# A change to a kernel

A Trainium2 kernel in Tile. Each change is traced through the code before it is run; then its result is given, and at the end why.

## The inputs

The reference program's inputs, by name, type and shape:

~~~text
L0_attn_inputs: float32 [8, 1024, 128]
L0_attn_ln_gamma: float32 [128]
L0_attn_ln_beta: float32 [128]
L0_attn_Wq: float32 [16, 16]
L0_attn_bq: float32 [16]
L0_attn_Wk: float32 [16, 16]
L0_attn_bk: float32 [16]
L0_attn_Wv: float32 [16, 16]
L0_attn_bv: float32 [16]
L0_attn_Wp: float32 [16, 16]
L0_attn_u_bias: float32 [8, 16]
L0_attn_v_bias: float32 [8, 16]
L0_attn_Wo: float32 [128, 128]
L0_attn_bo: float32 [128]
L0_ffn_Wr1: float32 [128, 64]
L0_ffn_br1: float32 [64]
L0_ffn_ln_scale: float32 [64]
L0_ffn_ln_bias: float32 [64]
L0_ffn_Wr2: float32 [64, 8]
L0_ffn_br2: float32 [8]
L0_ffn_W1: float32 [8, 128, 1024]
L0_ffn_b1: float32 [8, 1024]
L0_ffn_W2: float32 [8, 512, 128]
L0_ffn_b2: float32 [8, 128]
~~~

## The kernel

This version passes the check below. Parts that the changes do not touch are left out, as marked.

~~~python
import math
from contextlib import ExitStack
import numpy as np
import concourse.bass as bass
import concourse.bass_types as bass_types
import concourse.tile as tile
from concourse import mybir
from concourse.masks import make_identity
from concourse._compat import with_exitstack
F32 = mybir.dt.float32
BF16 = mybir.dt.bfloat16
I32 = mybir.dt.int32
AF = mybir.ActivationFunctionType
ALU = mybir.AluOpType
AX = mybir.AxisListType
PSUM = bass.MemoryType.PSUM
P = 128
NB, S, D = 8, 1024, 128
H, DH = 8, 16
HG = 4
NG = H // HG
NT = S // P
NTT = NB * NT
QB = 512
NQ = S // QB
TQ = QB // P
NE, FF = 8, 512
NFC = FF // P
DR = 64
BT = 256
HB = BT // P
WBUFS, XBUFS = 4, 7
NPAIR = 2 * NB * S
NBLK = NPAIR // BT + NE - 1
NB_A = NB - 2
# ... lines 36 to 38 left out
REG = NB * S + BT
KB = NB * S // BT
XW = D + 2
WW = 2 * FF + NFC * D + 2 * NFC + 1
SCALE = 1.0 / math.sqrt(D)
BIG = -1.0e30
PBUFS = 3
NRT = 2 * NT
ROUTES = {1: 0, 3: NRT, 5: 2 * NRT, 7: 3 * NRT}
C_PPAD, C_RPAD = 0, 256
C_BM, C_ONE, C_BLK = 768, 776, 777
C_END = 905
def _constants():
# ... lines 52 to 88 left out
    rev = np.tile(NE - np.arange(NE), (P, 1))
# ... lines 90 to 111 left out
def kernel_body(ctx: ExitStack, tc: tile.TileContext, a: dict, out: bass.AP):
# ... lines 113 to 115 left out
    keep = ctx.enter_context(tc.tile_pool(name="keep", bufs=1))
    dram = ctx.enter_context(tc.tile_pool(name="dram", bufs=1, space=bass.MemoryType.DRAM))
    xs = dram.tile([NE * REG + BT, XW], F32, name="xs")
    ys = dram.tile([NPAIR + NB2 * BT, D], F32, name="ys")
    xall = keep.tile([P, NTT, D], F32, name="xall")
    nc.sync.dma_start(xall[:, 0:NT, :], x_v[:, 0:NT, :])
    ident = keep.tile([P, P], F32, name="ident")
    make_identity(nc, ident)
    ones = keep.tile([P, P], F32, name="ones")
    nc.gpsimd.memset(ones, 1.0)
    wr1_sb = keep.tile([P, DR], F32, name="wr1_sb")
    wr2_sb = keep.tile([DR, NE], F32, name="wr2_sb")
    wr2h = keep.tile([DR, NE], F32, name="wr2h")
    lns = keep.tile([DR, 2], F32, name="lns")
    lt = keep.tile([P, P], F32, name="lt")
    rev = keep.tile([P, NE], F32, name="rev")
    rows_bc = keep.tile([P, DR + NE + D], F32, name="rows_bc")
    mv1 = keep.tile([P, NTT, 2], F32, name="mv1")
    mv2 = keep.tile([P, NTT, 2], F32, name="mv2")
    r1 = keep.tile([P, NTT], F32, name="r1")
    offs = keep.tile([P, NE], F32, name="offs")
    dsts = keep.tile([P, NTT, 2], I32, name="dsts")
    zero = keep.tile([P, HB * XW], F32, name="zero")
    onesb = keep.tile([P, P], BF16, name="onesb")
    nc.vector.memset(onesb, 1.0)
    ltb = keep.tile([P, P], BF16, name="ltb")
    wo_p = keep.tile([P, D], F32, name="wo_p")
    rxs = [keep.tile([P, QB], F32, name=f"rx{g}") for g in range(NG)]
    brow = keep.tile([P, 2, NBLK], I32, name="brow")
    yoff = keep.tile([P, NB2, HB], I32, name="yoff")
    base = keep.tile([P, 2, NE], F32, name="base")
    rem_a = keep.tile([P, NE], F32, name="rem_a")
    rk = ctx.enter_context(tc.tile_pool(name="rk", bufs=1))
    rk3 = ctx.enter_context(tc.tile_pool(name="rk3", bufs=3))
    inv = dram.tile([2, P, TQ * HG], F32, name="inv")
    rk2 = ctx.enter_context(tc.tile_pool(name="rk2", bufs=2))
    ps_ms = ctx.enter_context(tc.tile_pool(name="ps_ms", bufs=1, space=PSUM))
    def bank(name):
        return ps_ms.tile([P, QB], F32, name=name, tag="ms")
    outbox, sent, fetched, tails = [], [], [], []
    def apart(these, earlier):
        for i in these:
            for j in earlier:
                tc.declare_no_dep(i, j, reason="other rows")
    def late_scatter(scatter, k, n):
        ins = scatter(k, n).ins
        apart([ins], fetched + tails)
        sent.append(ins)
    def rsqrt(pool, r, var, eps, use=""):
        n = var.shape[1]
        v = pool.tile([P, NRT], F32, name="rs_v", tag=f"rs_v{use}")[:, 0:n]
        s = pool.tile([P, NRT], F32, name="rs_s", tag=f"rs_s{use}")[:, 0:n]
        nc.vector.tensor_scalar(v, var, float(eps), None, ALU.add)
        nc.vector.tensor_scalar(s.bitcast(I32), v.bitcast(I32), 1, None, ALU.logical_shift_right)
        yield -1
        nc.vector.tensor_scalar(r.bitcast(I32), s.bitcast(I32), -1.0, 1597463007.0, ALU.mult, ALU.add)
        yield -1
        for _ in range(3):
            nc.vector.tensor_tensor(s, r, r, ALU.mult)
            nc.vector.scalar_tensor_tensor(s, s, -0.5, v, ALU.mult, ALU.mult)
            yield -1
            nc.vector.scalar_tensor_tensor(r, s, 1.5, r, ALU.add, ALU.mult)
            yield -1
    def moments(pool, mv, src, n):
        st = pool.tile([P, 6], F32, name=f"st_{n}", tag="bnst")
        nc.vector.bn_stats(st, src)
        nc.vector.bn_aggr(mv[:, n, :], st)
    def col(mv, k):
        return mv[:, :, k:k + 1].rearrange("p n o -> p (n o)")
    xs_v = bass_types.dram_disjoint_views(xs, 2 * NTT)
# ... lines 186 to 188 left out
    with ExitStack() as at:
        apk = at.enter_context(tc.tile_pool(name="apk", bufs=2))
        acst = at.enter_context(tc.tile_pool(name="acst", bufs=1))
        sct = [at.enter_context(tc.tile_pool(name=f"ps_s{k}", bufs=1, space=PSUM)) for k in range(6)]
        ps_av = at.enter_context(tc.tile_pool(name="ps_av", bufs=1, space=PSUM))
        gb = acst.tile([P, 2], F32, name="gb")
        blk = acst.tile([P, P], F32, name="blk")
        nc.scalar.dma_start(blk, a["cst"][:, C_BLK:C_BLK + P])
        kus = [acst.tile([P, S], F32, name=f"ku{g}") for g in range(NG)]
        kls = [acst.tile([P, S + 1], F32, name=f"kl{g}") for g in range(NG)]
        for t in kls:
            nc.vector.memset(t[:, S:S + 1], 0.0)
        identb = acst.tile([P, P], BF16, name="identb")
        make_identity(nc, identb)
        mu = acst.tile([P, P + 1], BF16, name="mu")
# ... lines 204 to 206 left out
        wide = acst.tile([P, (2 * TQ - 1) * P], F32, name="wide")
# ... lines 208 to 212 left out
        blkb = acst.tile([P, P], BF16, name="blkb")
# ... lines 214 to 216 left out
        spl = [acst.tile([P, TQ, P], BF16, name=f"spl{k}") for k in range(2)]
        for t in spl:
            nc.vector.memset(t, 0.0)
        wv_p = acst.tile([P, HG, NG, DH], F32, name="wv_p")
        bv = acst.tile([P, 1], F32, name="bv")
        halfs = acst.tile([P, NG], F32, name="halfs")
        vas = [acst.tile([P, NT, HG, 3, DH], F32, name=f"va{k}") for k in range(2)]
# ... lines 224 to 227 left out
        wc = [acst.tile([P, 2, P], F32, name=f"wc{g}") for g in range(NG)]
        bias = [acst.tile([P, 2], F32, name=f"bias{g}") for g in range(NG)]
        with tc.tile_pool(name="setup", bufs=1) as sp:
            cst = sp.tile([P, C_BLK], F32, name="cst")
            nc.scalar.dma_start(cst, a["cst"][:, 0:C_BLK])
            small = sp.tile([DH, 4, DH], F32, name="small")
            for i, n in enumerate(("Wq", "Wk", "Wv", "Wp")):
                nc.scalar.dma_start(small[:, i, :], a[n])
            sb = sp.tile([DH, 3], F32, name="sb")
            for i, n in enumerate(("bq", "bk", "bv")):
                nc.scalar.dma_start(sb[:, i:i + 1], a[n].rearrange("(p o) -> p o", o=1))
            rep = sp.tile([DH, P], F32, name="rep")
            nc.scalar.dma_start(rep, a["rep"])
            uv = sp.tile([P, 2], F32, name="uv")
# ... lines 242 to 245 left out
            row = sp.tile([1, DR + NE + D], F32, name="row")
# ... lines 247 to 271 left out
            rp = sp.tile([P, 67], F32, name="rp")
# ... lines 273 to 279 left out
            def blocks(dst, i, h0, n):
                nc.vector.tensor_tensor(
                    dst,
                    rp[:, DH * i:DH * i + DH].unsqueeze(1).to_broadcast([P, n, DH]),
                    cst[:, C_BM + h0:C_BM + h0 + n].unsqueeze(2).to_broadcast([P, n, DH]),
                    ALU.mult,
                )
            wq_p = [sp.tile([P, HG, 32], F32, name=f"wq_p{g}") for g in range(NG)]
            wk_p = [sp.tile([P, HG, 32], F32, name=f"wk_p{g}") for g in range(NG)]
# ... lines 289 to 293 left out
            wq_b = sp.tile([P, H, DH], F32, name="wq_b")
            blocks(wq_b, 0, 0, H)
            wp_b = sp.tile([P, H, DH], F32, name="wp_b")
# ... lines 297 to 299 left out
            wqT = sp.tile([P, P], F32, name="wqT")
            nc.vector.tensor_copy(wqT, pt[:, 0:P])
            bcol = sp.tile([P, 2], F32, name="bcol")
            nc.vector.tensor_tensor(bcol, uv, rp[:, 64:65].to_broadcast([P, 2]), ALU.add)
            for g in range(NG):
# ... lines 305 to 308 left out
                gm = sp.tile([P, 2, P], F32, name=f"gm{g}")
# ... lines 310 to 320 left out
        ap1 = at.enter_context(tc.tile_pool(name="ap1", bufs=1))
        ap2 = at.enter_context(tc.tile_pool(name="ap2", bufs=2))
        app = at.enter_context(tc.tile_pool(name="app", bufs=PBUFS))
        blocks_ = [(b, g, qc) for b in range(NB) for g in range(NG) for qc in range(NQ)]
        units = [_units(qc) for qc in range(NQ)]
        NU = len(units[0])
        a_units = [("own", TQ - 1)] + [("oth", t) for t in range(TQ)] + [("dia", 0)] + [("own", t) for t in range(TQ - 1)]
        def flat(t):
            return t.rearrange("p j c -> p (j c)")
        def prepare(b):
            sl = slice(b * NT, (b + 1) * NT)
            for n in range(b * NT, (b + 1) * NT):
                moments(rk, mv1, xall[:, n, :], n)
                if n % 2:
                    yield
            var, var2 = col(mv1, 1)[:, sl], rk.tile([P, NT], F32, name=f"var2{b}", tag="var2")
            rb = rk.tile([P, NT], F32, name=f"rb{b}", tag="rb")
            yield from rsqrt(rk, r1[:, sl], var, 1e-5, "p")
            nc.vector.tensor_tensor(var2, r1[:, sl], r1[:, sl], ALU.mult)
            nc.vector.tensor_tensor(var2, var2, var, ALU.mult)
            yield
            yield from rsqrt(rk, rb, var2, 1e-5, "p")
            nc.vector.tensor_tensor(r1[:, sl], r1[:, sl], rb, ALU.mult)
            xn = ap1.tile([P, NT, D], F32, name=f"xn{b}", tag="xn")
            nc.gpsimd.tensor_tensor(xn, xall[:, sl, :], col(mv1, 0)[:, sl].unsqueeze(2).to_broadcast([P, NT, D]), ALU.subtract)
            nc.gpsimd.tensor_tensor(xn, xn, r1[:, sl].unsqueeze(2).to_broadcast([P, NT, D]), ALU.mult)
            yield
            nc.gpsimd.tensor_tensor(xall[:, sl, :], xall[:, sl, :], rows_bc[:, DR + NE:].unsqueeze(1).to_broadcast([P, NT, D]), ALU.add)
            xts[b] = xt = ap1.tile([P, S], F32, name=f"xT{b}", tag="xT")
# ... lines 350 to 356 left out
        def spare(name):
            return ap2.tile([P, 2, TQ, P], F32, name=name, tag="up")[:, 0].rearrange("p t c -> p (t c)")
        def keys(b, g, s):
            u, xt, kl, ku, bs = f"{b}_{g}", xts[b], kls[g], kus[g], bias[g]
            tbs = []
            for hf in range(NQ):
                tb = apk.tile([P, 2, QB], F32, name=f"tb{u}_{hf}", tag="tb")
                nc.sync.dma_start(tb, a["tab"][g][:, :, hf * QB:hf * QB + QB])
                tbs.append(tb)
            yield 8
            z = apk.tile([P, S + 1], F32, name=f"z{u}", tag="z")
            zu = apk.tile([P, S], F32, name=f"zu{u}", tag="zu")
            kt = ap1.tile([P, S], F32, name=f"kt{u}", tag="kt")
            s.update(zs=(z, zu), ks=(kl, ku))
            nc.vector.memset(z[:, S:S + 1], 0.0)
            yield
            for hf in range(NQ):
                c, tb = slice(hf * QB, hf * QB + QB), tbs[hf]
                for k, t in enumerate((z, kt)):
                    yield 0
                    pq = bank(f"pq{u}_{hf}_{k}")
                    nc.tensor.matmul(pq, lhsT=wc[g][:, k, :], rhs=xt[:, c], start=True, stop=True)
                    nc.vector.scalar_tensor_tensor(t[:, c], pq, bs[:, k:k + 1], tb[:, k, :], ALU.add, ALU.mult)
                    yield
                zs = spare(f"zs{u}_{hf}")
                nc.gpsimd.tensor_scalar(zs, kt[:, c], halfs[:, 1:2], None, ALU.mult)
                nc.gpsimd.tensor_tensor(z[:, c], z[:, c], zs, ALU.add)
            for j in range(HG):
                r, e = 32 * j, 32 * j + DH
                nc.sync.dma_start(kl[r:e, 0:S], kt[r:e, :])
                nc.sync.dma_start(ku[r:e, :], kt[r:e, :])
                nc.sync.dma_start(zu[r:e, :], z[r:e, 0:S])
                nc.sync.dma_start(zu[e:r + 32, :], z[e:r + 32, 1:S + 1])
            yield
        def values(b):
            xt, va = xts[b], vas[b % 2]
            vt = ap2.tile([P, S + 1], F32, name=f"vt{b}", tag="vt")
            for g in range(NG):
                state[b, g].update(vt=vt, va=va[:, :, :, g:g + 2, :])
            nc.vector.memset(vt[:, S:S + 1], 0.0)
            for hf in range(NQ):
                c = slice(hf * QB, hf * QB + QB)
                yield 0
                pv = bank(f"pv{b}_{hf}")
                nc.tensor.matmul(pv, lhsT=wv_p.rearrange("p j g d -> p (j g d)"), rhs=xt[:, c], start=True, stop=True)
                nc.scalar.activation(vt[:, c], pv, AF.Identity, bias=bv)
                yield
            for hf in range(NQ):
                yield 0
                pt = bank(f"vt{b}_{hf}")
                for n in range(TQ):
                    k = hf * QB + n * P
                    nc.tensor.transpose(pt[:, n * P:(n + 1) * P], vt[:, k:k + P], ident)
                to = va[:, hf * TQ:(hf + 1) * TQ].rearrange("p n j o d -> p (n j) o d")
                pt_ = pt.rearrange("p (m g d) -> p m g d", g=NG, d=DH)
                for g in range(NG):
                    nc.scalar.copy(to[:, :, 2 * g, :], pt_[:, :, g, :])
                yield
        def band(n):
            b, g, qc = blocks_[n]
            s, q0 = state[b, g], qc * QB
            pd = ap1.tile([P, QB], F32, name=f"pd{n}", tag="pd")
# ... lines 419 to 425 left out
            bs = ap3.tile([P, QB], F32, name=f"bs{n}", tag="bs")
# ... lines 427 to 435 left out
        def scores(k):
            return sct[k].tile([P, QB], F32, name=f"sc{k}", tag=f"sc{k}")
        def pieces_a(n, k):
            qc = blocks_[n][2]
            q0, o0 = qc * QB, (1 - qc) * QB
            kind, t = a_units[k]
            if kind == "dia":
                return [(1, q0 + t * P, q0 + t * P, P, t * P) for t in range(TQ)]
            if kind == "oth":
                return [(1 - qc, q0 + t * P, o0, QB, 0)]
            w = (t + 1) * P
            return [(0, q0 + t * P, q0, w, 0)] + ([(1, q0 + t * P, q0 + w, QB - w, w)] if t < TQ - 1 else [])
        def pieces_b(n, k):
            qc = blocks_[n][2]
            return [(up, kt * P, qc * QB + c0, c1 - c0, c0) for up, kt, c0, c1 in units[qc][k][0]]
# ... lines 451 to 466 left out
        def open_a(n, k):
            kind, t = a_units[k]
            return (kind, blocks_[n][2], t) == ("oth", 0, TQ - 1)
        def greatest(n, k, js, ps):
# ... lines 471 to 475 left out
            for j, p in zip(js, ps):
                if kind == "oth":
                    nc.vector.tensor_reduce(oth[:, t, j:j + 1], p, AX.X, ALU.max)
                else:
                    m0 = (TQ - 1 - t) * P
                    jk = ap1.tile([P, QB], F32, name=f"jk{n}_{k}_{j}", tag="jk")
                    nc.vector.tensor_tensor_reduce(jk, p, wide[:, m0:m0 + QB], 1.0, 3.0 * BIG,
                                                   ALU.add, ALU.max, own[:, t, j:j + 1])
        def copy_up(n, js, i, p, up):
            nc.scalar.copy(up[:, i].rearrange("p t c -> p (t c)"), p)
        def diagonal(n, js, up):
            nc.gpsimd.affine_select(out=up, in_=up, compare_op=ALU.is_ge, fill=BIG, base=-2,
                                    pattern=[[0, len(js)], [0, TQ], [1, P]], channel_multiplier=-1)
            yield
            nc.vector.tensor_reduce(mx[n][:, 3].rearrange("p t j -> p j t")[:, js[0]:js[0] + len(js), :], up, AX.X, ALU.max)
            yield
        def lower(n, j, p, first):
            r = slice(32 * j, 32 * j + 32)
            nc.tensor.matmul(p, lhsT=onesb[r, :], rhs=mts[n][r, :], start=first, stop=not first)
        def power(n, k, js, ps, between):
            if (n, k) not in pxs:
                pxs[n, k] = app.tile([P, HG, QB], F32, name=f"px{n}_{k}", tag="px")
            for j, p in zip(js, ps):
                nc.scalar.activation(pxs[n, k][:, j, :], p, AF.Exp)
                if between:
                    between.pop(0)()
        def cut(n, k):
            px = pxs[n, k]
            for up, c, lo, hi in units[blocks_[n][2]][k][1]:
                w = px[:, :, lo:hi]
                if up == 2:
                    nc.gpsimd.memset(px[0:1, :, lo:hi], 0.0)
                elif up:
                    nc.gpsimd.affine_select(out=w, in_=w, compare_op=ALU.is_ge, fill=0.0, base=c - P - 2 - lo,
                                            pattern=[[0, HG], [-1, hi - lo]], channel_multiplier=1)
                else:
                    nc.gpsimd.affine_select(out=w, in_=w, compare_op=ALU.is_ge, fill=0.0, base=0,
                                            pattern=[[0, HG], [1, hi - lo]], channel_multiplier=-1)
        def shifts(n):
            sp_ = spl[n % 2].rearrange("p t (j x) -> p t j x", x=32)
            most = ap2.tile([P, TQ, HG], F32, name=f"most{n}", tag="most")
# ... lines 517 to 525 left out
            pt = ps_ms.tile([P, QB], BF16, name=f"mt{n}", tag="ms")
            for t in range(TQ):
                nc.tensor.transpose(pt[:, t * P:(t + 1) * P], spl[n % 2][:, t, :], identb)
            mts[n] = ap3.tile([P, QB], BF16, name=f"mT{n}", tag="mT")
            nc.scalar.copy(mts[n], pt)
            yield
        def weigh(n, k, split):
            b, g, qc = blocks_[n]
            va, px = state[b, g]["va"], pxs.pop((n, k))
            if k == 0:
                avs[n] = ps_av.tile([P, QB], F32, name=f"av{n}", tag="av")
# ... lines 537 to 545 left out
        def beside(n):
# ... lines 547 to 551 left out
            eb = ap1.tile([P, QB], F32, name=f"eb{n}", tag="eb")
# ... lines 553 to 559 left out
        def close(n):
            b, g, qc = blocks_[n]
            cx = rk3.tile([P, QB], F32, name=f"cx{n}", tag="cx")
            nc.vector.tensor_tensor(cx, avs.pop(n), ebs.pop(n), ALU.add)
            sm = rk2.tile([P, TQ * HG], F32, name=f"sm{n}", tag="sm")
# ... lines 565 to 568 left out
            rd = rk2.tile([P, TQ * HG], F32, name=f"rd{n}", tag="rd")
# ... lines 570 to 598 left out
        def small(name, shape, u, dt=F32):
            return rk.tile([P] + shape, dt, name=f"{name}{u}", tag=name)
        def route(t0, late):
            u, sl, nt = f"{t0}", slice(t0, t0 + NRT), NRT
            quads = [range(k, k + TQ) for k in range(0, nt, TQ)]
            n_q = len(quads)
            w = [P, TQ, D]
            wh = [P, TQ, DR]
            rw = small("rw", [nt, XW], u)
            r2 = small("r2", [nt], u)
            yield from rsqrt(rk, r2, col(mv2, 1)[:, sl], 1e-5)
            def rows(q):
                qs = slice(t0 + q[0], t0 + q[-1] + 1)
                xn = rw[:, q[0]:q[-1] + 1, 0:D]
                nc.gpsimd.tensor_tensor(xn, xall[:, qs, :], col(mv2, 0)[:, qs].unsqueeze(2).to_broadcast(w), ALU.subtract)
                nc.gpsimd.tensor_tensor(xn, xn, r2[:, q[0]:q[-1] + 1].unsqueeze(2).to_broadcast(w), ALU.mult)
            hs = small("hs", [nt, DR], u)
            mvh = small("mvh", [nt, 2], u)
            xlTs, hTs, ths = {}, {}, {}
            def turned(q):
                pt = bank(f"yt{u}_{q[0]}")
                for i, n in enumerate(q):
                    nc.tensor.transpose(pt[:, i * P:(i + 1) * P], rw[:, n, 0:D], ident)
                xlTs[q] = rk2.tile([P, QB], F32, name=f"xlT{u}_{q[0]}", tag="xlT")
                nc.scalar.copy(xlTs[q], pt)
            def narrowed(q):
                ph = bank(f"ph{u}_{q[0]}")[:, 0:TQ * DR].rearrange("p (n k) -> p n k", k=DR)
                xlT = xlTs.pop(q)
                for i in range(TQ):
                    nc.tensor.matmul(ph[:, i, :], lhsT=xlT[:, i * P:(i + 1) * P], rhs=wr1_sb, start=True, stop=True)
                nc.vector.tensor_tensor(hs[:, q[0]:q[-1] + 1, :], ph, rows_bc[:, 0:DR].unsqueeze(1).to_broadcast(wh), ALU.add)
            rows(quads[0])
            yield
            rows(quads[1])
            yield
            for i in range(n_q + 2):
                if i < n_q:
                    yield 0
                    turned(quads[i])
                    if i + 2 < n_q:
                        rows(quads[i + 2])
                if i >= 2:
                    for n in quads[i - 2][0:2]:
                        moments(rk2, mvh, hs[:, n, :], n)
                yield
                if 1 <= i <= n_q:
                    yield 0
                    narrowed(quads[i - 1])
                if i >= 2:
                    for n in quads[i - 2][2:4]:
                        moments(rk2, mvh, hs[:, n, :], n)
                yield
            rh = small("rh", [nt], u)
            yield from rsqrt(rk, rh, col(mvh, 1), 1e-6)
            lg = small("lg", [nt, NE], u)
            def scaled(q):
                hq = hs[:, q[0]:q[-1] + 1, :]
                nc.gpsimd.tensor_tensor(hq, hq, col(mvh, 0)[:, q[0]:q[-1] + 1].unsqueeze(2).to_broadcast(wh), ALU.subtract)
                nc.gpsimd.tensor_tensor(hq, hq, rh[:, q[0]:q[-1] + 1].unsqueeze(2).to_broadcast(wh), ALU.mult)
            def turned2(q):
                pt = bank(f"ht{u}_{q[0]}")[0:DR, :]
                for i, n in enumerate(q):
                    nc.tensor.transpose(pt[:, i * P:(i + 1) * P], hs[:, n, :], ident)
                hTs[q] = hT = rk2.tile([DR, QB], F32, name=f"hT{u}_{q[0]}", tag="hT")
                if late:
                    nc.scalar.activation(hT, pt, AF.Gelu_apprx_tanh, bias=lns[:, 1:2], scale=lns[:, 0:1])
                    return
                nc.scalar.activation(hT, pt, AF.Identity, bias=lns[:, 1:2], scale=lns[:, 0:1])
                ths[q] = th = rk.tile([DR, QB], F32, name=f"th{u}_{q[0]}", tag="th")
                nc.gpsimd.tensor_tensor(th, hT, hT, ALU.mult)
                nc.gpsimd.tensor_scalar(th, th, 0.044715, 1.0, ALU.mult, ALU.add)
                nc.gpsimd.tensor_tensor(th, th, hT, ALU.mult)
            def logits(q):
                pl = bank(f"pl{u}_{q[0]}")[:, 0:TQ * NE].rearrange("p (n k) -> p n k", k=NE)
                hT = hTs.pop(q)
                for i in range(TQ):
                    nc.tensor.matmul(pl[:, i, :], lhsT=hT[:, i * P:(i + 1) * P], rhs=wr2_sb if late else wr2h, start=True, stop=True)
                nc.vector.tensor_tensor(lg[:, q[0]:q[-1] + 1, :], pl, rows_bc[:, DR:DR + NE].unsqueeze(1).to_broadcast([P, TQ, NE]), ALU.add)
            scaled(quads[0])
            yield
            for i in range(n_q + 2 - late):
                if i < n_q:
                    yield 0
                    turned2(quads[i])
                    if i + 1 < n_q:
                        scaled(quads[i + 1])
                if not late and 1 <= i <= n_q:
                    q = quads[i - 1]
                    nc.vector.scalar_tensor_tensor(hTs[q], ths.pop(q), 1.0, hTs[q], ALU.add, ALU.mult)
                yield
                k = i - 1
                if 0 <= k < n_q:
                    yield 0
                    logits(quads[k])
                if not late and i < n_q:
                    q = quads[i]
                    nc.scalar.activation(ths[q], ths[q], AF.Tanh, scale=0.7978845608028654)
                yield
            def over(t):
                return t.unsqueeze(2).to_broadcast([P, nt, NE])
            ex, tt = small("ex", [nt, NE], u), small("tt", [nt, NE], u)
            ss = [small(f"s{k}", [nt, NE], u) for k in range(2)]
# ... lines 701 to 707 left out
            def first(sel, src, m):
                nc.vector.tensor_reduce(m, src, AX.X, ALU.max)
                nc.vector.tensor_tensor(tt, src, over(m), ALU.is_equal)
                yield
                nc.vector.tensor_tensor(tt, tt, rev.unsqueeze(1).to_broadcast([P, nt, NE]), ALU.mult)
                nc.vector.tensor_reduce(top, tt, AX.X, ALU.max)
                yield
                nc.vector.tensor_tensor(sel, tt, over(top), ALU.is_equal)
                yield
# ... lines 717 to 741 left out
            for k in range(2):
# ... lines 743 to 746 left out
                nc.vector.tensor_copy(slot[:, :, k], top)
            def labels(k):
                nc.gpsimd.tensor_copy(rw[:, :, D:D + 1], ms[k].unsqueeze(2))
                nc.gpsimd.tensor_copy(rw[:, :, D + 1:XW].bitcast(I32), dsts[:, sl, k:k + 1])
            def scatter(k, n):
                return nc.gpsimd.indirect_dma_start(
                    xs_v[2 * (t0 + n) + k], bass.IndirectOffsetOnAxis(ap=slot[:, n, k:k + 1], axis=0), rw[:, n, :], None)
            if late:
                for k in range(2):
                    outbox.append(lambda k=k: labels(k))
                    outbox.extend(lambda k=k, n=n: late_scatter(scatter, k, n) for n in range(nt))
                return
            for k in range(2):
                labels(k)
                yield
                for n in range(nt):
                    scatter(k, n)
                    if n % 2:
                        yield
                if k == 0:
                    for _ in range(3):
                        yield
        def flat_of(tag, name, nb, m):
            t = rk2.tile([P, QB], F32, name=f"{tag}{name}", tag="xlT")
            return t[:, 0:nb * m].rearrange("p (i e) -> p i e", e=m)
        def blocks_of(nb, n, name):
# ... lines 773 to 776 left out
            yield
            nc.vector.tensor_scalar(tri, tri, 0.0, None, ALU.is_ge)
            nc.vector.tensor_tensor(tri, tri, n.unsqueeze(1).to_broadcast([P, m, m]), ALU.mult)
            yield
            ends = small(f"ends{name}", [m], "")
# ... lines 782 to 796 left out
        def tab(name, pattern, base=0, chan=0):
            t = rk.tile([P] + [c for _, c in pattern], F32, name=name, tag=name)
            nc.gpsimd.iota(t, pattern=pattern, base=base, channel_multiplier=chan, allow_small_or_imprecise_dtypes=True)
            return t
        def count(n, c, op, first):
            m = c.shape[1]
            st = rk2.tile([P, QB], F32, name=f"st{first}", tag="xlT")[:, 0:m * KB].rearrange("p (e k) -> p e k", k=KB)
            nc.gpsimd.iota(st, pattern=[[0, m], [BT, KB]], base=first * BT, channel_multiplier=0, allow_small_or_imprecise_dtypes=True)
            yield
            nc.vector.tensor_tensor(st, c.unsqueeze(2).to_broadcast([P, m, KB]), st, op)
            yield
            nc.vector.tensor_reduce(n, st, AX.X, ALU.add)
            yield
# ... lines 810 to 888 left out
        cxs, xts, state, bands, mx, mts, pxs, avs, ebs = {}, {}, {}, {}, {}, {}, {}, {}, {}
        groups = [(b, g) for b in range(NB) for g in range(NG)]
        ap3 = at.enter_context(tc.tile_pool(name="ap3", bufs=2))
        LAG_B, LAG_W = NU + 2, NU + 4
        total = len(blocks_) * NU
        last = total + LAG_W
        never = 2 * last
        side = []
        def add(slot, due, gap, make, *args):
            side.append((2 * slot, due, gap, make, args))
        for m, (b, g) in enumerate(groups):
            state[b, g] = {}
            t0 = 2 * NU * m
            if m > 0:
                if g == 0:
                    add(t0 - 3 * NU - 3, t0 - 9, 1, prepare, b)
                add(t0 - NU - 1, t0 - 2, 1, keys, b, g, state[b, g])
                if g == 0:
                    add(t0 - NU + 7, t0 + 6, 1, values, b)
        for n in range(len(blocks_)):
            t0 = NU * n
            add(t0 + 2, t0 + 6, 3, band, n)
            add(t0 + LAG_B + 2, t0 + LAG_B + 8, 1, beside, n)
        def run(gen):
            for _ in gen:
                pass
        with tc.manual_schedule():
            run(prepare(0))
            run(keys(0, 0, state[0, 0]))
            run(values(0))
            side.sort(key=lambda e: e[0])
            live, routes = [], []
            def aside(h, sparing):
                if routes and not any(e["due"] == never for e in live):
                    live.append(dict(due=never, next=h + 1, gap=1, gate=False, steps=routes.pop(0)))
                while side and side[0][0] <= h:
                    _, due, gap, make, args = side.pop(0)
                    live.append(dict(due=due, next=h, gap=gap, gate=False, steps=make(*args)))
                used = False
                more = 0 if h < 2 * (NU * 4 * NB_A) else 1 if h < 2 * total and not sparing else 3 if h >= 2 * total else 0
                waiting = sum(e["gate"] and e["next"] <= h for e in live)
                for e in sorted(live, key=lambda e: e["due"]):
                    while e["next"] <= h:
                        if e["gate"]:
                            if used or (sparing and waiting < 2 and h // 2 < e["due"] < never):
                                break
                            used, e["gate"] = True, False
                        did = next(e["steps"], "end")
                        if did is None and e["due"] == never and more > 0:
                            more -= 1
                            continue
                        if did == "end":
                            live.remove(e)
                            break
                        if did == 0:
                            e["gate"] = True
                        else:
                            e["next"] = h + (abs(did) if isinstance(did, int) else e["gap"])
            def now(t, lag):
                return divmod(t - lag, NU) if lag <= t < total + lag else None
            free, soon = [0, 1], [2, 3, 4, 5]
            begun = {}
            for t in range(last):
                ua, ub = now(t, 0), now(t, LAG_B)
                if ua and ua[1] == 0:
                    mx[ua[0]] = ap2.tile([P, 4, TQ, HG], F32, name=f"mx{ua[0]}", tag="mx")
                for half in range(2):
# ... lines 956 to 977 left out
                    if ua and a_units[ua[1]][0] == "dia":
                        up = ap2.tile([P, 2, TQ, P], F32, name=f"up{ua[0]}_{half}", tag="up")
# ... lines 980 to 995 left out
                    elif w:
                        run(av)
                        if w[1] == NU - 1:
                            cl = close(w[0])
                            next(cl)
                            live.append(dict(due=t + 8, next=2 * t + 3, gap=2 if t < last - NU else 1, gate=False, steps=cl))
                    if half == 1 and ua and ua[1] == NU - 1:
                        sh = shifts(ua[0])
                        next(sh)
                        live.append(dict(due=0, next=2 * t + 4, gap=1, gate=False, steps=sh))
                    aside(2 * t + half, half == 0)
            late = [e["steps"] for e in sorted(live, key=lambda e: e["due"])]
            assert not side and all(e["due"] < never for e in live)
    ys_v = bass_types.dram_disjoint_views(ys, NBLK * HB)
    wp = ctx.enter_context(tc.tile_pool(name="wp", bufs=WBUFS))
    xp = ctx.enter_context(tc.tile_pool(name="xp", bufs=XBUFS))
    f2 = ctx.enter_context(tc.tile_pool(name="f2", bufs=2))
    f3 = ctx.enter_context(tc.tile_pool(name="f3", bufs=3))
    f5 = ctx.enter_context(tc.tile_pool(name="f5", bufs=5))
    ps_h = ctx.enter_context(tc.tile_pool(name="ps_h", bufs=4, space=PSUM))
    ps_x = ctx.enter_context(tc.tile_pool(name="ps_x", bufs=1, space=PSUM))
    ps_y = ctx.enter_context(tc.tile_pool(name="ps_y", bufs=1, space=PSUM))
    ps_t = ctx.enter_context(tc.tile_pool(name="ps_t", bufs=1, space=PSUM))
    def fetch(to, src, k, i, most, n):
        row = nc.sync.value_load(brow[0:1, k, i:i + 1], min_val=0, max_val=most)
        rows = src[bass.ds(row, n), :]
        if n > P:
            rows = rows.rearrange("(p r) x -> p (r x)", p=P)
        return nc.sync.dma_start(to, rows).ins
    def fetch_rows(i):
        xb = xp.tile([P, HB, XW], F32, name=f"xb{i}", tag="xb")
        ins = fetch(xb.rearrange("p r x -> p (r x)"), xs, 1, i, NE * REG, BT)
        if i < NB1:
            apart([ins], sent + tails)
            fetched.append(ins)
        return xb
    def fetch_weights(i):
        wb = wp.tile([P, WW], F32, name=f"wb{i}", tag="wb")
        fetch(wb, a["wx"], 0, i, (NE - 1) * P, P)
        return wb
    def turn_in(i, xb):
        pt = ps_x.tile([P, BT], F32, name=f"xp{i}", tag="x")
        for k in range(HB):
            nc.tensor.transpose(pt[:, k * P:(k + 1) * P], xb[:, k, 0:D], ident)
        xt = f2.tile([P, BT], F32, name=f"xt{i}", tag="xt")
        nc.vector.tensor_copy(xt, pt)
        return xt
    W2_0, B1_0 = 2 * FF, 2 * FF + NFC * D
    B2_0 = B1_0 + 2 * NFC
    def hidden(i, wb, xt):
        gt = f2.tile([P, NFC, BT], F32, name=f"gt{i}", tag="gt")
        for c in range(NFC):
            ph = ps_h.tile([P, 2, BT], F32, name=f"h{i}_{c}", tag="h")
            nc.tensor.matmul(ph[:, 1, :], lhsT=wb[:, FF + c * P:FF + (c + 1) * P], rhs=xt, start=True, stop=True)
            nc.tensor.matmul(ph[:, 0, :], lhsT=wb[:, c * P:(c + 1) * P], rhs=xt, start=True, stop=True)
            gl = f3.tile([P, BT], F32, name=f"gl{i}_{c}", tag="gl")
            nc.scalar.activation(gl, ph[:, 1, :], AF.Gelu_apprx_tanh, bias=wb[:, B1_0 + NFC + c:B1_0 + NFC + c + 1])
            nc.vector.scalar_tensor_tensor(gt[:, c, :], ph[:, 0, :], wb[:, B1_0 + c:B1_0 + c + 1], gl, ALU.add, ALU.mult)
            beside_experts()
        return gt
    def result(i, wb, xb, gt):
        y = ps_y.tile([P, BT], F32, name=f"y{i}", tag="y")
        for c in range(NFC):
            nc.tensor.matmul(y, lhsT=wb[:, W2_0 + c * D:W2_0 + (c + 1) * D], rhs=gt[:, c, :], start=(c == 0), stop=(c == NFC - 1))
        yb = f2.tile([P, BT], F32, name=f"yb{i}", tag="yb")
        nc.scalar.activation(yb, y, AF.Identity, bias=wb[:, B2_0:B2_0 + 1])
        return i, xb, yb
    def send(i, xb, yb):
        pt = ps_t.tile([P, HB, D], F32, name=f"yp{i}", tag="t")
        for k in range(HB):
            nc.tensor.transpose(pt[:, k, :], yb[:, k * P:(k + 1) * P], ident)
        yo = f5.tile([P, HB, D], F32, name=f"yo{i}", tag="yo")
        nc.vector.tensor_tensor(yo, pt, xb[:, :, D:D + 1].to_broadcast([P, HB, D]), ALU.mult)
        to = f5.tile([P, HB], I32, name=f"to{i}", tag="to")
# ... lines 1070 to 1081 left out
    fin = ctx.enter_context(tc.tile_pool(name="fin", bufs=3))
    FT = NT // 2
    gathered, others = [], []
    def gather(n):
        yk = fin.tile([P, 2, FT, D], F32, name=f"yk{n}", tag="yk")
        for k in range(2):
            r0 = k * NB * S + n * FT * P
            ins = nc.sync.dma_start(yk[:, k], ys[r0:r0 + FT * P, :].rearrange("(n p) e -> p n e", p=P)).ins
            if n < NB_A * NT // FT:
                apart([ins], others)
                gathered.append(ins)
        return yk
    def finish(n, yk, eng):
        sl = slice(n * FT, (n + 1) * FT)
        eng.tensor_tensor(yk[:, 0], yk[:, 0], xall[:, sl, :], ALU.add)
        nc.vector.tensor_tensor(yk[:, 0], yk[:, 0], yk[:, 1], ALU.add)
        nc.scalar.dma_start(out_v[:, sl, :], yk[:, 0])
    def rest():
        for g in late:
            yield from g
        while routes:
            yield from routes.pop(0)
    steps, gate = rest(), [0]
    def beside_experts():
        gate[0] += 1
        if gate[0] > 0:
            did = next(steps, None)
            gate[0] = 0 if did is None else -2 if did == 0 else -2 * did
# ... lines 1110 to 1151 left out
def _expert_rows(w1, w2, b1, b2):
    w1, w2, b1, b2 = (np.asarray(v, np.float32) for v in (w1, w2, b1, b2))
    parts = [
        w1,
        w2.reshape(NE, NFC, P, D).transpose(0, 2, 1, 3).reshape(NE, P, NFC * D),
        b1.reshape(NE, 2 * NFC, P).transpose(0, 2, 1),
        b2[:, :, None],
    ]
    return np.concatenate(parts, axis=2).reshape(NE * P, WW)
_ATTN = ["inputs", "ln_gamma", "ln_beta", "Wq", "bq", "Wk", "bk", "Wv", "bv", "Wp", "u_bias", "v_bias", "Wo", "bo"]
_FFN = ["Wr1", "br1", "ln_scale", "ln_bias", "Wr2", "br2", "W1", "b1", "W2", "b2"]
def kernel(**inputs):
# ... lines 1164 to 1169 left out
    for n, v in given.items():
        v = np.ascontiguousarray(v)
        arrays[f"in_{n}"] = v
        aps[n] = nc.dram_tensor(f"in_{n}", v.shape, mybir.dt.from_np(v.dtype), kind="ExternalInput").ap()
    out = nc.dram_tensor("out_0", (NB, S, D), F32, kind="ExternalOutput").ap()
# ... lines 1175 to 1179 left out
~~~

## The check

Each version is built for the chip and then run in the instruction-level simulator with its race detector on. The run must end, and the outputs must be finite and agree with the reference within bounds. A version can fail by a data race, a semaphore race, a deadlock, NaN or inf, wrong values, a read of memory that it has not written, or a refusal by the build. The simulator fills memory that was never written with NaN and refuses most reads of bytes that still belong to an earlier tile. Tile gives a tile its slot at its first write; tiles of one tag take their slots in the order in which the code first writes them, while other ready work may be reordered; a deadlock over slots is found when the kernel is built.

## Change 1, to the kernel above

~~~diff
--- before.py
+++ after.py
@@ -161,21 +161,21 @@
         ins = scatter(k, n).ins
         apart([ins], fetched + tails)
         sent.append(ins)
-    def rsqrt(pool, r, var, eps, use=""):
+    def rsqrt(eng, pool, r, var, eps, use=""):
         n = var.shape[1]
         v = pool.tile([P, NRT], F32, name="rs_v", tag=f"rs_v{use}")[:, 0:n]
         s = pool.tile([P, NRT], F32, name="rs_s", tag=f"rs_s{use}")[:, 0:n]
         nc.vector.tensor_scalar(v, var, float(eps), None, ALU.add)
         nc.vector.tensor_scalar(s.bitcast(I32), v.bitcast(I32), 1, None, ALU.logical_shift_right)
-        yield -1
+        yield
         nc.vector.tensor_scalar(r.bitcast(I32), s.bitcast(I32), -1.0, 1597463007.0, ALU.mult, ALU.add)
-        yield -1
+        yield
         for _ in range(3):
-            nc.vector.tensor_tensor(s, r, r, ALU.mult)
-            nc.vector.scalar_tensor_tensor(s, s, -0.5, v, ALU.mult, ALU.mult)
-            yield -1
-            nc.vector.scalar_tensor_tensor(r, s, 1.5, r, ALU.add, ALU.mult)
-            yield -1
+            eng.tensor_tensor(s, r, r, ALU.mult)
+            eng.tensor_tensor(s, s, v, ALU.mult)
+            eng.tensor_scalar(s, s, -0.5, 1.5, ALU.mult, ALU.add)
+            eng.tensor_tensor(r, r, s, ALU.mult)
+            yield
     def moments(pool, mv, src, n):
         st = pool.tile([P, 6], F32, name=f"st_{n}", tag="bnst")
         nc.vector.bn_stats(st, src)
@@ -331,21 +331,21 @@
             sl = slice(b * NT, (b + 1) * NT)
             for n in range(b * NT, (b + 1) * NT):
                 moments(rk, mv1, xall[:, n, :], n)
-                if n % 2:
-                    yield
+                yield
             var, var2 = col(mv1, 1)[:, sl], rk.tile([P, NT], F32, name=f"var2{b}", tag="var2")
             rb = rk.tile([P, NT], F32, name=f"rb{b}", tag="rb")
-            yield from rsqrt(rk, r1[:, sl], var, 1e-5, "p")
-            nc.vector.tensor_tensor(var2, r1[:, sl], r1[:, sl], ALU.mult)
-            nc.vector.tensor_tensor(var2, var2, var, ALU.mult)
-            yield
-            yield from rsqrt(rk, rb, var2, 1e-5, "p")
-            nc.vector.tensor_tensor(r1[:, sl], r1[:, sl], rb, ALU.mult)
+            eng = nc.gpsimd if b else nc.vector
+            yield from rsqrt(eng, rk, r1[:, sl], var, 1e-5, "p")
+            eng.tensor_tensor(var2, r1[:, sl], r1[:, sl], ALU.mult)
+            eng.tensor_tensor(var2, var2, var, ALU.mult)
+            yield
+            yield from rsqrt(eng, rk, rb, var2, 1e-5, "p")
+            eng.tensor_tensor(r1[:, sl], r1[:, sl], rb, ALU.mult)
             xn = ap1.tile([P, NT, D], F32, name=f"xn{b}", tag="xn")
             nc.gpsimd.tensor_tensor(xn, xall[:, sl, :], col(mv1, 0)[:, sl].unsqueeze(2).to_broadcast([P, NT, D]), ALU.subtract)
             nc.gpsimd.tensor_tensor(xn, xn, r1[:, sl].unsqueeze(2).to_broadcast([P, NT, D]), ALU.mult)
             yield
-            nc.gpsimd.tensor_tensor(xall[:, sl, :], xall[:, sl, :], rows_bc[:, DR + NE:].unsqueeze(1).to_broadcast([P, NT, D]), ALU.add)
+            yield 2
             xts[b] = xt = ap1.tile([P, S], F32, name=f"xT{b}", tag="xT")
             for hf in range(NQ):
                 yield 0
@@ -354,6 +354,8 @@
                     nc.tensor.transpose(pt[:, n * P:(n + 1) * P], xn[:, hf * TQ + n, :], ident)
                 nc.scalar.activation(xt[:, hf * QB:(hf + 1) * QB], pt, AF.Identity, bias=gb[:, 1:2], scale=gb[:, 0:1])
                 yield
+            nc.gpsimd.tensor_tensor(xall[:, sl, :], xall[:, sl, :], rows_bc[:, DR + NE:].unsqueeze(1).to_broadcast([P, NT, D]), ALU.add)
+            yield
         def spare(name):
             return ap2.tile([P, 2, TQ, P], F32, name=name, tag="up")[:, 0].rearrange("p t c -> p (t c)")
         def keys(b, g, s):
@@ -606,7 +608,8 @@
             wh = [P, TQ, DR]
             rw = small("rw", [nt, XW], u)
             r2 = small("r2", [nt], u)
-            yield from rsqrt(rk, r2, col(mv2, 1)[:, sl], 1e-5)
+            eng = nc.vector if late else nc.gpsimd
+            yield from rsqrt(eng, rk, r2, col(mv2, 1)[:, sl], 1e-5)
             def rows(q):
                 qs = slice(t0 + q[0], t0 + q[-1] + 1)
                 xn = rw[:, q[0]:q[-1] + 1, 0:D]
@@ -632,24 +635,22 @@
             rows(quads[1])
             yield
             for i in range(n_q + 2):
-                if i < n_q:
-                    yield 0
-                    turned(quads[i])
-                    if i + 2 < n_q:
-                        rows(quads[i + 2])
-                if i >= 2:
-                    for n in quads[i - 2][0:2]:
+                for k in range(4):
+                    if k == 0 and i < n_q:
+                        yield 0
+                        turned(quads[i])
+                        if i + 2 < n_q:
+                            rows(quads[i + 2])
+                    if k == 2 and 1 <= i <= n_q:
+                        yield 0
+                        narrowed(quads[i - 1])
+                    if i >= 2:
+                        n = quads[i - 2][k]
                         moments(rk2, mvh, hs[:, n, :], n)
-                yield
-                if 1 <= i <= n_q:
-                    yield 0
-                    narrowed(quads[i - 1])
-                if i >= 2:
-                    for n in quads[i - 2][2:4]:
-                        moments(rk2, mvh, hs[:, n, :], n)
-                yield
+                    if k % 2 == 0 or i >= 2:
+                        yield
             rh = small("rh", [nt], u)
-            yield from rsqrt(rk, rh, col(mvh, 1), 1e-6)
+            yield from rsqrt(eng, rk, rh, col(mvh, 1), 1e-6)
             lg = small("lg", [nt, NE], u)
             def scaled(q):
                 hq = hs[:, q[0]:q[-1] + 1, :]
@@ -676,15 +677,19 @@
                 nc.vector.tensor_tensor(lg[:, q[0]:q[-1] + 1, :], pl, rows_bc[:, DR:DR + NE].unsqueeze(1).to_broadcast([P, TQ, NE]), ALU.add)
             scaled(quads[0])
             yield
+            scaled(quads[1])
+            yield
             for i in range(n_q + 2 - late):
+                if not late and 1 <= i <= n_q:
+                    q = quads[i - 1]
+                    th = ths.pop(q)
+                    nc.gpsimd.tensor_scalar(th, th, 1.0, None, ALU.add)
+                    nc.gpsimd.tensor_tensor(hTs[q], th, hTs[q], ALU.mult)
                 if i < n_q:
                     yield 0
+                    if i + 2 < n_q:
+                        scaled(quads[i + 2])
                     turned2(quads[i])
-                    if i + 1 < n_q:
-                        scaled(quads[i + 1])
-                if not late and 1 <= i <= n_q:
-                    q = quads[i - 1]
-                    nc.vector.scalar_tensor_tensor(hTs[q], ths.pop(q), 1.0, hTs[q], ALU.add, ALU.mult)
                 yield
                 k = i - 1
                 if 0 <= k < n_q:
@@ -756,16 +761,16 @@
                     outbox.append(lambda k=k: labels(k))
                     outbox.extend(lambda k=k, n=n: late_scatter(scatter, k, n) for n in range(nt))
                 return
-            for k in range(2):
-                labels(k)
-                yield
-                for n in range(nt):
-                    scatter(k, n)
-                    if n % 2:
+            def scatters():
+                for k in range(2):
+                    labels(k)
+                    yield
+                    for n in range(nt):
+                        scatter(k, n)
                         yield
-                if k == 0:
-                    for _ in range(3):
-                        yield
+                    if k == 0:
+                        yield 3
+            leaving.append(scatters())
         def flat_of(tag, name, nb, m):
             t = rk2.tile([P, QB], F32, name=f"{tag}{name}", tag="xlT")
             return t[:, 0:nb * m].rearrange("p (i e) -> p i e", e=m)
@@ -901,8 +906,8 @@
             t0 = 2 * NU * m
             if m > 0:
                 if g == 0:
-                    add(t0 - 3 * NU - 3, t0 - 9, 1, prepare, b)
-                add(t0 - NU - 1, t0 - 2, 1, keys, b, g, state[b, g])
+                    add(t0 - 3 * NU + 2, t0 - 9, 1, prepare, b)
+                add(t0 - NU - 1, t0 - 2 * NU, 1, keys, b, g, state[b, g])
                 if g == 0:
                     add(t0 - NU + 7, t0 + 6, 1, values, b)
         for n in range(len(blocks_)):
@@ -917,10 +922,12 @@
             run(keys(0, 0, state[0, 0]))
             run(values(0))
             side.sort(key=lambda e: e[0])
-            live, routes = [], []
+            live, routes, leaving = [], [], []
             def aside(h, sparing):
                 if routes and not any(e["due"] == never for e in live):
                     live.append(dict(due=never, next=h + 1, gap=1, gate=False, steps=routes.pop(0)))
+                while leaving:
+                    live.append(dict(due=never - 1, next=h + 1, gap=1, gate=False, steps=leaving.pop(0)))
                 while side and side[0][0] <= h:
                     _, due, gap, make, args = side.pop(0)
                     live.append(dict(due=due, next=h, gap=gap, gate=False, steps=make(*args)))
@@ -934,7 +941,7 @@
                                 break
                             used, e["gate"] = True, False
                         did = next(e["steps"], "end")
-                        if did is None and e["due"] == never and more > 0:
+                        if did is None and e["due"] >= never - 1 and more > 0:
                             more -= 1
                             continue
                         if did == "end":
@@ -1005,7 +1012,7 @@
                         live.append(dict(due=0, next=2 * t + 4, gap=1, gate=False, steps=sh))
                     aside(2 * t + half, half == 0)
             late = [e["steps"] for e in sorted(live, key=lambda e: e["due"])]
-            assert not side and all(e["due"] < never for e in live)
+            assert not side and all(e["due"] < never - 1 for e in live)
     ys_v = bass_types.dram_disjoint_views(ys, NBLK * HB)
     wp = ctx.enter_context(tc.tile_pool(name="wp", bufs=WBUFS))
     xp = ctx.enter_context(tc.tile_pool(name="xp", bufs=XBUFS))
~~~

### Trace

1. The hunks, in order.
   - `rsqrt` takes `eng` first. The Newton steps go to `eng` as four instructions, and `yield -1` becomes `yield`. Tags `rs_v*` and `rs_s*`.
   - `prepare`: one yield per moment, Newton on Pool for b > 0, the `xall` add moved behind the xT activations, and a `yield 2`.
   - `route`: `eng`, a four-part moments loop over `hs`/`mvh`, `scaled` one quad further ahead, and the `th`/`hT` product moved to Pool.
   - The early scatters become a generator put on `leaving`, reading `rw`, `slot`, `dsts`, `ms`.
   - `add`: prepare starts at `t0 - 3 * NU + 2`, and keys are due at `t0 - 2 * NU`.
   - `aside` and the final assert handle due `never - 1`.

2. Is the new Newton step the same function? Before: s = -0.5·r²·v, then r = (s+1.5)·r. Now s = r², s = s·v, s = -0.5·s + 1.5, r = r·s. These are equal up to rounding. The shift and the integer seed stay on VectorE. All Pool operands are SBUF F32, so the Trainium skill's rule that GpSimd cannot access PSUM is not touched. The Pool chain works per partition, so no Q7 core reads what another Q7 core wrote, and the edges come from Tile. The four printed callers all pass `eng`; a caller in a left-out line cannot be judged.

3. Do concurrent users of `rs_v` collide? prepare uses suffix "p" and route uses "". Only one route has due `never` at a time, and prepares lie 36 slots apart, so each tag has one owner.

4. Is prepare finished before its readers? `a_units` has 1+4+1+3 = 9 entries, so NU = 9. For batch b with start t0, prepare begins at t0-25. Half-steps: 8 moments, 5, 1, 5, 1, then 2, which is 22. So `xts[b]` is set at about t0-14. Two gated transposes follow, on odd halves while sparing. Keys first reads `xts[b]` at t0-10, so the name exists. Its first matmul comes at half-offset 9, about t0-5.5. Sparing lifts at prepare's due, t0-9, so a few gates lost to band or beside still leave room. At b = 1, t0 = 36 and the start is 11, so nothing is negative.

5. `xT` has one buffer. Is xT(b) first written after the last readers of xT(b-1)? keys(b-1,1) begins at t0-28 and issues its matmuls by roughly t0-22. values(b-1) began near t0-38. xT(b) is written from t0-14. All those readers are already issued.

6. Does anything read `xall` between its old and new add positions? xn reads it before the add either way. The batch's own attention closes after t0+21, while the add is issued near t0-12. The in-place write touches only `sl`, and Tile orders it behind xn's read.

7. Keys with the early due ignore sparing. `kls[g]` is a kept tile, so issue order decides its contents. Minimum path: 8 halves, 1, four gates at offsets 9 to 12, DMAs at offset 13, about t0-3.5. The previous user of group g is m-2, whose pass B ends at unit t0-8 (t - 11 < t0 - 18). Those reads are issued first, and Tile gives the DMA its wait on them. beside for m-2's last block starts at t0-14 with due t0-8. Its lines are left out, but its start leaves 21 halves.

8. Tag `up` has two slots, shared by `spare` and the diagonal tiles. With immediate gates: zs0 at offset 11, up0 at 12, up1 at 13, zs1 in the aside of 13. up1 follows zs0, whose two Pool readers are already issued. zs1 needs up0's slot, hence diagonal's affine and reduce. Can that close a cycle? The reduce is a VectorE instruction that depends on Pool's affine. A cycle closes if the affine stands behind zs1 on Pool. The lines that queue diagonal are left out, so its exact half cannot be fixed. The old gates gave a different interleaving. This stays a possible deadlock with no printed line that proves it.

9. Route arithmetic: with n_q = 4, i = 0..5, `turned` runs for 0..3, `narrowed(quads[i-1])` for i = 1..4, moments of quad i-2 for i = 2..5. Each quad is narrowed one trip before its moments. `scaled` runs for 0, 1, then i+2 = 2, 3: each quad once, before its `turned2`. `ths[q]` gets its Tanh at the end of trip i. Trip i+1 adds 1 and multiplies into `hTs[q]` before `logits`. The single `th` slot now has its last read issued before the next `th` is written, and the two `hT` slots hold trips i-1 and i.

10. Can a new route overwrite `rw` before the detached scatters are issued? `rw` has one buffer. If the next `rows(quads[0])` on Pool came ahead of an old scatter on Pool, the slot wait would be a deadlock. Routes arrive with closes of blocks 7, 15, 23: 72 slots, or 144 halves, apart. A route spends 5+2+20+5+2+12 = 46 halves plus the selection part (partly left out, perhaps 20 to 25) plus gate delays. Scatters then take 2·(1+16) plus the pause, about 37. The sum is about 105 plus gates, against roughly 150 before the next `rows`. The old path was about 64 plus the same unknown part, so growth is near 20 halves. The scatters have no `yield 0` gate and `gap=1`, so apart from the pause they advance every half.

11. The last early route: block 23 closes at t = 228, h about 460. The loop ends at h = 601. From h = 432, `more` gives a second step on each odd half, and three extra from 576. `due >= never - 1` lets scatters use it too, so the assert `due < never - 1` should hold and `leaving` is drained at the next aside. Block 31 closes at t = 300, so the late route falls into `rest()`, which never uses `leaving`. Early scatters are therefore all issued ahead of every fetch, and their dependency on `xs` stays.

12. `leaving` is a local of `tile_block_kernel`, bound before any route runs, so the closure resolves. `yield 3` becomes `next = h + 3`. In `rest`, plain yields replace -1 and only slow the pace.

13. Weighing: no certain fault. The riskiest new access is the detached scatters' read of single-buffered `rw`. It closes on the 144-half spacing of routes. The `up` interleaving of step 8 is second, a possible slot deadlock. The forecast is that the check is passed, with deadlock the likeliest failure.

Verdict before the run: it passes the check (chance of passing: 72 in 100).

### Result

The version passed the check. It also gave the right result on a Trainium2 chip.

## Why change 1 passed

A near version deadlocked:

~~~text
DeadlockException: Deadlock detected!
Tile th0_4_6796 (needed by I-6797, InstTensorTensor from kernel.py::669) is waiting for a slot of tag 'th' of pool 'rk' (bufs=1); all of that tag's slots are held by th0_0_6703.
If the tiles on a line above must be live at the same time, raise bufs= for their tag or give some of them another tag.
  line 1182, in kernel: with tile.TileContext(nc) as tc:
~~~

From that version to this one:

~~~diff
--- before.py
+++ after.py
@@ -681,4 +681,9 @@
             yield
             for i in range(n_q + 2 - late):
+                if not late and 1 <= i <= n_q:
+                    q = quads[i - 1]
+                    th = ths.pop(q)
+                    nc.gpsimd.tensor_scalar(th, th, 1.0, None, ALU.add)
+                    nc.gpsimd.tensor_tensor(hTs[q], th, hTs[q], ALU.mult)
                 if i < n_q:
                     yield 0
@@ -686,9 +691,4 @@
                         scaled(quads[i + 2])
                     turned2(quads[i])
-                if not late and 1 <= i <= n_q:
-                    q = quads[i - 1]
-                    th = ths.pop(q)
-                    nc.gpsimd.tensor_scalar(th, th, 1.0, None, ALU.add)
-                    nc.gpsimd.tensor_tensor(hTs[q], th, hTs[q], ALU.mult)
                 yield
                 k = i - 1
~~~

The easiest place to break is tag `th`: pool `rk` has `bufs=1`, and `turned2` takes the slot by its first write, `nc.gpsimd.tensor_tensor(th, hT, hT, ALU.mult)`. In this version trip i first runs the `nc.gpsimd.tensor_scalar(th, th, 1.0, None, ALU.add)` and `nc.gpsimd.tensor_tensor(hTs[q], th, hTs[q], ALU.mult)` of quad i-1, so the slot's last reader stands ahead of the next writer on Pool's queue.

The near version placed that pair after `turned2(quads[i])`. On trip 1 the square for `th0_4` needs the slot of `th0_0`, whose last readers stand behind it on the same in-order queue. The message names exactly this: I-6797, an InstTensorTensor, wants tag 'th', and `th0_0_6703` holds the only slot. I-6797 is that square: the message gives kernel.py::669, and counting back from the hunk that begins at new line 677 puts `nc.gpsimd.tensor_tensor(th, hT, hT, ALU.mult)` on line 669.

In the kernel before the change the product also followed `turned2`, but it was `nc.vector.scalar_tensor_tensor`, on another queue, so VectorE could free the slot while Pool waited. Moving it to Pool made the order matter.

The rule, from the code and the message: within one engine's order, the last use of a single-slot tile must precede the first write of its successor.

The trace in hindsight. The forecast was right. Step 9 decided it: the `th` slot's "last read issued before the next `th` is written". It did not say that the move to Pool made this necessary, and step 13 ranked `rw` and `up` as the risks instead.

False steps: step 8, "whose two Pool readers": `zs` has one Pool writer, `tensor_scalar`, and one Pool reader, `tensor_tensor`. Step 12, "only slow the pace": in `beside_experts` a plain yield sets `gate[0]` to 0 and -1 sets it to 2; both admit the next step at the next call, and `rsqrt` now yields 5 times, not 8.

The pass settles the doubts on `up` (step 8), `rw` (step 10) and the assert (step 11). Steps 4, 7, 8, 10 and 11 rested partly on left-out lines or estimates.

To carry over. When a change moves the last reader of a `bufs=1` tile onto the engine that first writes the next tile of that tag, check that under manual scheduling the reader is issued before that write.
